# A change to a kernel

A Trainium2 kernel in raw Bass. Each change is traced through the code before it is run; then its result is given, and at the end why.

## The inputs

From the reference program:

~~~python
kernel_name = 'mk_macaron_d1_jaxref_r8_813a41'
~~~

The reference program's inputs, by name, type and shape:

~~~text
L0_attn_x: float32 [16, 512, 128]
L0_attn_Wq: float32 [128, 128]
L0_attn_bq: float32 [128]
L0_attn_Wk: float32 [128, 128]
L0_attn_bk: float32 [128]
L0_attn_Wv: float32 [128, 128]
L0_attn_bv: float32 [128]
L0_attn_Wo: float32 [128, 128]
L0_attn_bo: float32 [128]
L0_attn_head_mask: float32 [16]
L0_ffn_gate_w: float32 [8, 128]
L0_ffn_w_gate: float32 [8, 128, 176]
L0_ffn_w_up: float32 [8, 128, 176]
L0_ffn_w_down: float32 [8, 176, 128]
L0_ffn_sw_gate: float32 [128, 352]
L0_ffn_sw_up: float32 [128, 352]
L0_ffn_sw_down: float32 [352, 128]
~~~

## The kernel

This version passes the check below. Parts that the changes do not touch are left out, as marked.

~~~python
import concourse.bass as bass
from concourse import mybir
from contextlib import ExitStack
F32 = mybir.dt.float32
F32R = mybir.dt.float32r
BF16 = mybir.dt.bfloat16
U32 = mybir.dt.uint32
I32 = mybir.dt.int32
ALU = mybir.AluOpType
ACT = mybir.ActivationFunctionType
AX = mybir.AxisListType
P = 128
D = 128
# ... lines 14 to 16 left out
S = 512
NT = S // P
NB = 16
NT2 = 2 * NT
# ... lines 21 to 26 stand in the diff
NBLK = 2 * NB * S // BLK + SPARE
CAP = NB * S + BLK
RW = D + 4
UPS = 3 * P
WCOLS = 2 * UPS + 4 * P
HEADS, HD = 16, 8
QUAD = 4
NQ = HEADS // QUAD
COLS = 32
PRODUCTS = ((0, 0), (0, 1), (1, 0))
ROWS = P // QUAD
# ... lines 38 to 42 left out
EPS = 1e-5
TOPK_EPS = 1e-20
SCALE = 2.5
# ... lines 46 to 50 left out
class Turn:
    def __init__(self, j, k):
        self.j, self.k, self.par = j, k, k % 2
# ... lines 54 to 56 left out
    def half(self, per, more=0):
        const = (self.k // 2) * per + more
        return const if isinstance(self.j, int) else self.j * per + const
    def step(self, n):
        return Turn(self.j, self.k + n)
    def of(self, dram):
        return dram[self.k] if isinstance(self.j, int) else dram[self.j * 2 + self.k]
def need(eng, sem, value):
    if isinstance(value, int) and value <= 0:
        return
    eng.wait_ge(sem, value)
# ... lines 68 to 70 left out
class Setup:
    OWN = 4
    LATE = 11
    def __init__(self, nc, ctx, w, dram, weights, mid):
        self.nc, self.w, self.dram, self.weights = nc, w, dram, weights
        sb = lambda name, shape, dt=F32: ctx.enter_context(nc.sbuf_tensor(name, shape, dt))
        sem = lambda name: nc.alloc_semaphore(name=name)
# ... lines 78 to 90 left out
        last, low, pack = swidth(STILES - 1), UPS, self.pack
# ... lines 92 to 98 left out
        for at, full in ((0, self.own_gate), (P, self.own_up)):
            self.splits.append((self.own_loaded, 64, full[:, :, 0:P], pack[:, :, at:at + P], pack[:, :, low + at:low + at + P]))
        for at, full in ((2 * P, self.own_gate), (2 * P + 64, self.own_up)):
            self.splits.append((self.own_loaded, 64, full[:, :, P:F], pack[:, :, at:at + REST],
                                pack[:, :, low + at:low + at + REST]))
        at = 2 * UPS
# ... lines 105 to 134 left out
        last = swidth(STILES - 1)
# ... lines 136 to 162 left out
    def high(self, act, n):
        for i in self.which(n):
            loaded, value, full, high, _ = self.splits[i]
# ... lines 166 to 181 left out
        for at in (2 * P + REST, 2 * P + 64 + REST):
# ... lines 183 to 193 left out
        self.stats = sb("stats", [P, NT, 6])
        self.mean_sum, self.mean_diff, self.m2 = sb("mean_sum", [P, NT]), sb("mean_diff", [P, NT]), sb("m2", [P, NT])
        self.mean, self.diff2, self.var_within = sb("mean", [P, NT]), sb("diff2", [P, NT]), sb("var_within", [P, NT])
        self.var_eps, self.rstd = sb("var_eps", [P, NT]), sb("rstd", [P, NT])
def statistics(nc, dve, x_of, n, collected, stats_done, var_ready, applied, steps_applied):
    V = nc.vector
    STEPS = 3
    def norm_stats(b):
        dve.wait_ge(collected, b.count(1, 1))
        for t in range(NT):
            last = V.bn_stats(n.stats[:, t, :], x_of(b)[:, t, :])
        last.then_inc(stats_done, 1)
    def norm_var(b):
        even_mean, even_m2, odd_mean, odd_m2 = (n.stats[:, :, i] for i in (1, 2, 4, 5))
        dve.wait_ge(stats_done, b.count(STEPS, 1))
        V.tensor_tensor(n.mean_sum[:], even_mean, odd_mean, ALU.add)
        V.tensor_tensor(n.mean_diff[:], even_mean, odd_mean, ALU.subtract)
        V.tensor_tensor(n.m2[:], even_m2, odd_m2, ALU.add).then_inc(stats_done, 1)
        dve.wait_ge(stats_done, b.count(STEPS, 2))
        need(dve, applied, b.count(steps_applied))
        V.tensor_scalar(n.mean[:], n.mean_sum[:], 0.5, None, ALU.mult)
        V.scalar_tensor_tensor(n.diff2[:], n.mean_diff[:], 0.25, n.mean_diff[:], ALU.mult, ALU.mult)
        V.tensor_scalar(n.var_within[:], n.m2[:], 1.0 / D, EPS, ALU.mult, ALU.add).then_inc(stats_done, 1)
        dve.wait_ge(stats_done, b.count(STEPS, 3))
        V.tensor_tensor(n.var_eps[:], n.diff2[:], n.var_within[:], ALU.add).then_inc(var_ready, 1)
    return norm_stats, norm_var
class AttentionFront:
    NORM_STEPS = 3
    PACK_DMA = (2 * len(PRODUCTS) + MAX_PARTS) * 16
    def __init__(self, nc, ctx, w, stream, results, slots):
        self.nc, self.w = nc, w
        sb = lambda n, shape, dt=F32: ctx.enter_context(nc.sbuf_tensor(f"attn_{n}", shape, dt))
        sem = lambda n: ctx.enter_context(nc.semaphore(f"attn_{n}"))
        pair = lambda make, n, *a: [make(f"{n}{i}", *a) for i in range(2)]
        self.stream, self.both = stream, pair(sb, "both", [P, NT, 2, D])
# ... lines 229 to 235 left out
        self.stats_done, self.var_ready, self.norm_step = sem("stats_done"), sem("var_ready"), sem("norm_step")
# ... lines 237 to 239 left out
        self.x_bank_filled, self.x_bank_drained = sem("x_bank_filled"), sem("x_bank_drained")
# ... lines 241 to 256 left out
    def pack_block(self, sp, b, o, c):
        part = PRODUCTS[c][o == "k"]
# ... lines 259 to 323 left out
    def values(self, dve, bank, b, n):
        w = self.w
        dve.wait_ge(self.x_bank_filled, n + 1)
        self.nc.vector.tensor_tensor(w.values[b.par][:, :, :, 0:HD],
                                     bank[:].rearrange("p (t h d) -> p t h d", t=NT, d=HD),
                                     w.bv[:].rearrange("p (h d) -> p h d", d=HD).unsqueeze(1)
                                     .to_broadcast([P, NT, HEADS, HD]), ALU.add).then_inc(self.x_bank_drained, 1)
# ... lines 331 to 340 left out
        self.z, self.tanh, self.first, self.second = wide("z"), wide("tanh"), wide("first"), wide("second")
        self.exps, self.scores, self.place = wide("exps"), wide("scores"), wide("place")
        self.first_ranks, self.second_ranks = wide("first_ranks"), wide("second_ranks")
        self.by_first, self.by_second = wide("by_first"), wide("by_second")
        self.denominator, self.inverse = wide("denominator"), wide("inverse")
        self.second_rank, self.total_inv, self.sum2_inv = narrow("second_rank"), narrow("total_inv"), narrow("sum2_inv")
        self.top, self.top2, self.total = narrow("top"), narrow("top2"), narrow("total")
        self.score1, self.score2, self.sum2, self.sum2_eps = (narrow(n) for n in ("score1", "score2", "sum2", "sum2_eps"))
        self.chosen = sb("chosen", [P, NT2, E], BF16)
        self.sent = sb("sent", [P, E])
        self.so_far = sb("so_far", [P, E], BF16)
def dispatch(nc, name, w, mid, queue, start=None, sent=None):
    LAG, AHEAD = 2, 3
    with ExitStack() as ctx:
        sb = lambda n, shape, dt=F32: ctx.enter_context(nc.sbuf_tensor(f"{name}_{n}", shape, dt))
# ... lines 356 to 368 stand in the diff
        xt_high, xt_low = ring(sb, "xt_high", 3, [P, 2, S], F32R), ring(sb, "xt_low", 3, [P, 2, S], F32R)
        silu = ring(sb, "silu", 2, [P, S])
# ... lines 371 to 376 left out
        after, passed = sb("after", [P, NBLK, E]), sb("passed", [P, NBLK, E])
# ... lines 378 to 384 left out
        moved, measured = sem("moved"), sem("measured")
        var_ready, rstd_ready, shift_ready = sem("var_ready"), sem("rstd_ready"), sem("shift_ready")
        normed, x_turned, xt_copied, xt_high_ready, xt_low_ready = (sem(n) for n in (
            "normed", "x_turned", "xt_copied", "xt_high_ready", "xt_low_ready"))
        logits_ready, z_ready, tanh_ready, routed = (sem(n) for n in ("logits_ready", "z_ready", "tanh_ready", "routed"))
        chosen_ready, ranked, rows_ready = sem("chosen_ready"), sem("ranked"), sem("rows_ready")
        so_far_ready = sem("so_far_ready")
        scattered = ring(sem, "scattered", XRING)
        gate_ready, up_ready, silu_ready, gated_ready = (sem(n) for n in (
            "gate_ready", "up_ready", "silu_ready", "gated_ready"))
# ... lines 395 to 401 stand in the diff
        block = ctx.enter_context(nc.Block())
        @block.sync
        def _(sp):
            if start:
                start.load(sp)
            sp.dma_start(queue.rows[E * CAP:E * CAP + SPARE * BLK, :], queue.pad[E * BLK:(E + SPARE) * BLK, :]).then_inc(padded, 16)
# ... lines 408 to 410 left out
            for e in range(E):
                at = sp.value_load(queue.pads_from[0:1, e:e + 1], min_val=0, max_val=E * CAP - BLK)
                sp.dma_start(queue.rows[bass.ds(at, BLK), :], queue.pad[e * BLK:(e + 1) * BLK, :]).then_inc(padded, 16)
# ... lines 414 to 421 stand in the diff
        def _(pe):
            def three(out, weights, high, low, start, stop):
# ... lines 424 to 448 left out
            def turn_x(k):
                pe.wait_ge(normed, k + 1)
                need(pe, xt_copied, k)
                for t in range(NT):
                    at = k % 2 * NT + t
                    last = nc.tensor.transpose(p_turn[:, t * P:(t + 1) * P], rows[k // 2 % XRING][:, at, 0:D], w.ident[:])
                last.then_inc(x_turned, 1)
            def logits(j):
                pe.wait_ge(xt_copied, 2 * j + 2)
                need(pe, rows_ready, j)
                for t in range(NT2):
                    half, cols = t // NT, slice(t % NT * P, (t % NT + 1) * P)
                    last = nc.tensor.matmul(p_route[:, t * E:(t + 1) * E], xt[j % 2][:, half, cols], w.gate_w[:],
                                            start=True, stop=True)
                last.then_inc(logits_ready, 1)
            def rank(j):
                pe.wait_ge(chosen_ready, j + 1)
                need(pe, so_far_ready, j + 1 - BEGUN)
                ones = g.chosen[:].rearrange("p t e -> p (t e)")
                out = p_route[:, 0:NT2 * E]
                nc.tensor.matmul(out, w.earlier[:], ones, start=True, stop=False)
                for t in range(1, NT2):
                    nc.tensor.matmul(p_route[:, t * E:NT2 * E], w.ones[:], ones[:, 0:(NT2 - t) * E], start=False, stop=False)
                nc.tensor.matmul(out, w.ones[:], g.so_far[:].unsqueeze(1).to_broadcast([P, NT2, E]),
                                 start=False, stop=True).then_inc(ranked, 1)
# ... lines 474 to 502 left out
        def _(act):
# ... lines 504 to 513 left out
            def y_copy(k):
                act.wait_ge(down_done, (k + 1) * STILES)
                need(act, y_turned, k)
# ... lines 517 to 523 stand in the diff
                    at = batch_of(k) * NT + t
                    last = nc.scalar.activation(rows[j % XRING][:, k % 2 * NT + t, 0:D], mid[:, at, :], ACT.Identity,
                                                bias=moment["shift"][:, at:at + 1], scale=moment["rstd"][:, at:at + 1])
                last.then_inc(normed, 1)
            def name_rows(j):
                nc.scalar.activation(rows[j % XRING][:, :, D], w.token[:, order[j] * NT2:(order[j] + 1) * NT2], ACT.Copy)\
# ... lines 530 to 573 left out
        def _(pool):
            def root(j):
                here = slice(order[j] * NT2, (order[j] + 1) * NT2)
                pool.wait_ge(var_ready, j + 1)
                nc.gpsimd.tensor_tensor(moment["rstd"][:, here], moment["var_eps"][:, here], w.minus_half[:], ALU.pow)\
                    .then_inc(rstd_ready, 1)
            if start:
# ... lines 581 to 588 stand in the diff
                pool.wait_ge(rows_ready, j + 1)
                pool.wait_ge(moved, j + 1)
                for t in range(NT2):
                    for choice in range(2):
                        nc.gpsimd.indirect_dma_start(
                            queue.rows, bass.IndirectOffsetOnAxis(ap=queue.slots[:, order[j], choice, t:t + 1], axis=0),
                            rows[j % XRING][:, t, :], None).then_inc(scattered[j % XRING], 16)
        @block.vector
        def _(dve):
            V = nc.vector
            STEPS = 3
            def norm(j):
                here = slice(order[j] * NT2, (order[j] + 1) * NT2)
# ... lines 602 to 606 left out
                last.then_inc(measured, 1)
                even_mean, even_m2, odd_mean, odd_m2 = (stats[:, here, i] for i in (1, 2, 4, 5))
                dve.wait_ge(measured, j * STEPS + 1)
                V.tensor_tensor(m["mean_sum"], even_mean, odd_mean, ALU.add)
                V.tensor_tensor(m["mean_diff"], even_mean, odd_mean, ALU.subtract)
                V.tensor_tensor(m["m2"], even_m2, odd_m2, ALU.add).then_inc(measured, 1)
                dve.wait_ge(measured, j * STEPS + 2)
                V.tensor_scalar(m["mean"], m["mean_sum"], 0.5, None, ALU.mult)
                V.scalar_tensor_tensor(m["diff2"], m["mean_diff"], 0.25, m["mean_diff"], ALU.mult, ALU.mult)
                V.tensor_scalar(m["var_within"], m["m2"], 1.0 / D, EPS, ALU.mult, ALU.add).then_inc(measured, 1)
                dve.wait_ge(measured, j * STEPS + 3)
                V.tensor_tensor(m["var_eps"], m["diff2"], m["var_within"], ALU.add).then_inc(var_ready, 1)
# ... lines 619 to 635 left out
            def add_shared(k):
                dve.wait_ge(y_turned, k + 1)
                here = mid[:, batch_of(k) * NT:(batch_of(k) + 1) * NT, :]
# ... lines 639 to 648 left out
            steps = [0]
            def step(instruction):
                instruction.then_inc(routed, 1)
                steps[0] += 1
                dve.wait_ge(routed, steps[0])
            def route(j, part):
                z, z2, is_second, first_rank = wide(1), wide(2), wide(3), narrow(0)
                scores, denominator, inverse = g.scores[:], g.denominator[:], g.inverse[:]
                second_rank, total_inv, sum2_inv = g.second_rank[:], g.total_inv[:], g.sum2_inv[:]
                rank = w.rank[:, 0:1, :].to_broadcast([P, NT2, E])
                here = rows[j % XRING]
# ... lines 660 to 715 left out
            def block_table():
# ... lines 717 to 736 left out
                places = queue.places[:].rearrange("p j c t -> p (j c t)")
# ... lines 738 to 745 left out
                table(V.tensor_reduce(moved_row[:], beyond[:], AX.X, ALU.add))
                V.tensor_tensor(queue.found_at[:].rearrange("p j c t -> p (j c t)"), places, moved_row[:], ALU.add)
# ... lines 748 to 750 left out
                start.masks(dve)
# ... lines 752 to 758 stand in the diff
                for s in range(2 * STILES):
# ... lines 760 to 779 left out
                        shift(j + 3)
# ... lines 781 to 789 stand in the diff
        sem = lambda n: ctx.enter_context(nc.semaphore(f"sent_{n}"))
        self.moment, self.stats, self.g = Moments(sb), sb("stats", [P, TOKENS, 6]), Gate(nc, ctx, "sent")
        self.rows = [sb(f"rows{i}", [P, NT2, RW]) for i in range(2)]
        self.centred, self.xt = sb("centred", [P, NT, D]), sb("xt", [P, 2, S])
        self.measured, self.var_ready, self.norm_step, self.normed = (sem(n) for n in (
            "measured", "var_ready", "norm_step", "normed"))
        self.exps_ready, self.routed, self.placed = sem("exps_ready"), sem("routed"), sem("placed")
        self.chosen_ready, self.so_far_ready, self.rows_ready = sem("chosen_ready"), sem("so_far_ready"), sem("rows_ready")
        self.scattered = [sem(f"scattered{i}") for i in range(2)]
        self.steps, self.places = 0, 0
    def clear(self, dve):
# ... lines 801 to 823 stand in the diff
        G.tensor_tensor(self.centred[:], front.stream[:, self.here(k), :], m["mean"].unsqueeze(2).to_broadcast([P, NT, D]),
                        ALU.subtract).then_inc(self.norm_step, 1)
        G.tensor_tensor(m["rstd"], m["var_eps"], self.w.minus_half[:, 0:NT], ALU.pow).then_inc(self.norm_step, 1)
        pool.wait_ge(self.norm_step, 2 * k + 2)
        need(pool, self.scattered[j % 2], SCATTERS * 16 * (j // 2))
        G.tensor_tensor(self.rows[j % 2][:, k % 2 * NT:(k % 2 + 1) * NT, 0:D], self.centred[:],
                        m["rstd"].unsqueeze(2).to_broadcast([P, NT, D]), ALU.mult).then_inc(self.normed, 1)
    def turn(self, pe, bank, k, n):
        pe.wait_ge(self.normed, k + 1)
        pe.wait_ge(self.x_bank_drained, n)
        for t in range(NT):
            last = self.nc.tensor.transpose(bank[:, t * P:(t + 1) * P], self.rows[k // 2 % 2][:, k % 2 * NT + t, 0:D],
                                            self.w.ident[:])
        last.then_inc(self.x_bank_filled, 1)
    def copy(self, act, bank, k, n):
        act.wait_ge(self.x_bank_filled, n + 1)
        self.nc.scalar.activation(self.xt[:, k % 2, :], bank[:], ACT.Copy).then_inc(self.x_bank_drained, 1)
    def logits(self, pe, bank, n):
        pe.wait_ge(self.x_bank_drained, n)
        for t in range(NT2):
            half, cols = t // NT, slice(t % NT * P, (t % NT + 1) * P)
            last = self.nc.tensor.matmul(bank[:, t * E:(t + 1) * E], self.xt[:, half, cols], self.w.gate_w[:],
                                         start=True, stop=True)
        last.then_inc(self.x_bank_filled, 1)
    def rank(self, pe, bank, j, n):
        matmul, g = self.nc.tensor.matmul, self.g
        pe.wait_ge(self.chosen_ready, j + 1)
        pe.wait_ge(self.so_far_ready, j + 1)
        pe.wait_ge(self.x_bank_drained, n)
        ones, out = g.chosen[:].rearrange("p t e -> p (t e)"), bank[:, 0:NT2 * E]
        matmul(out, self.w.earlier[:], ones, start=True, stop=False)
        for t in range(1, NT2):
            matmul(bank[:, t * E:NT2 * E], self.w.ones[:], ones[:, 0:(NT2 - t) * E], start=False, stop=False)
        matmul(out, self.w.ones[:], g.so_far[:].unsqueeze(1).to_broadcast([P, NT2, E]), start=False, stop=True)\
            .then_inc(self.x_bank_filled, 1)
    def exponentials(self, act, n):
        act.wait_ge(self.x_bank_drained, n + 1)
        self.nc.scalar.activation(self.g.exps[:], self.g.z[:], ACT.Exp).then_inc(self.exps_ready, 1)
    def route(self, dve, bank, queue, j, part, n):
        V, g, w = self.nc.vector, self.g, self.w
        per_token = lambda a: a.unsqueeze(2).to_broadcast([P, NT2, E])
# ... lines 865 to 918 stand in the diff
                            w.region[:].unsqueeze(1).to_broadcast([P, NT2, E]), ALU.add).then_inc(self.x_bank_drained, 1)
# ... lines 920 to 939 stand in the diff
        self.rows, self.results, self.weights, self.pad = rows, results, weights, pad
# ... lines 941 to 943 left out
        self.slots, self.places = sb("slots", [P, NPAIR, 2, NT2], U32), sb("places", [P, NPAIR, 2, NT2])
        self.found_at = sb("found_at", [P, NPAIR, 2, NT2], U32)
def experts(nc, name, w, queue, fills=(), in_place=False):
    with ExitStack() as ctx:
        sb = lambda n, shape, dt=F32: ctx.enter_context(nc.sbuf_tensor(f"{name}_{n}", shape, dt))
        pb = lambda n, shape=(P, S): ctx.enter_context(nc.psum_tensor(f"{name}_{n}", list(shape), F32))
        sem = lambda n: nc.alloc_semaphore(name=f"{name}_{n}")
        ring = lambda make, n, count, *a: [make(f"{n}{i}", *a) for i in range(count)]
        rows = ring(sb, "rows", 4, [P, NT, RW])
# ... lines 953 to 964 left out
        p_x = ring(pb, "p_x", 2)
# ... lines 966 to 974 left out
        sent = ring(sem, "sent", 3)
# ... lines 976 to 978 left out
        def _(sp):
# ... lines 980 to 1006 left out
        def _(pe):
# ... lines 1008 to 1018 left out
            def down(i):
                of, at = own[i % 3], 2 * UPS
# ... lines 1021 to 1056 left out
        def _(act):
# ... lines 1058 to 1103 left out
        def _(dve):
# ... lines 1105 to 1108 left out
            def meta(i):
                rank_of, here = queue.rank_of[:, i:i + 1], rows[i % 4]
# ... lines 1111 to 1158 left out
def collect(nc, name, mid, queue, dst):
    with ExitStack() as ctx:
        sb = lambda n, shape, dt=F32: ctx.enter_context(nc.sbuf_tensor(f"{name}_{n}", shape, dt))
        sem = lambda n: ctx.enter_context(nc.semaphore(f"{name}_{n}"))
        ring = lambda make, n, count, *a: [make(f"{n}{i}", *a) for i in range(count)]
        RING = 8
# ... lines 1165 to 1167 left out
        added, out_ready = sem("added"), sem("out_ready")
# ... lines 1169 to 1173 left out
        def _(sp):
# ... lines 1175 to 1178 left out
        def _(act):
# ... lines 1180 to 1184 left out
        def _(pool):
# ... lines 1186 to 1191 left out
        def _(dve):
# ... lines 1193 to 1195 left out
def attention(nc, w, front, sent, queue):
    UNITS = NQ * NT
    AHEAD = 8
    PAIRS = 2 * UNITS
    RING = 4 * QUAD
# ... lines 1201 to 1203 left out
    with ExitStack() as ctx:
        sb = lambda n, shape, dt=F32: ctx.enter_context(nc.sbuf_tensor(f"attn_{n}", shape, dt))
        pb = lambda n, shape=(P, S): ctx.enter_context(nc.psum_tensor(f"attn_{n}", list(shape), F32))
        sem = lambda n: ctx.enter_context(nc.semaphore(f"attn_{n}"))
# ... lines 1208 to 1212 left out
        exps = [sb(f"exps{i}", [P, 2, S]) for i in range(RING // 2)]
# ... lines 1214 to 1219 left out
        p_x = pb("p_x")
        packed, PACK_DMA = front.packed, front.PACK_DMA
        x_bank_filled, x_bank_drained = front.x_bank_filled, front.x_bank_drained
        max_tile, max_read, max_split = sem("max_tile"), sem("max_read"), sem("max_split")
        max_packed = pair(sem, "max_packed")
        exp_tile, exp_ready, pv_done = sem("exp_tile"), sem("exp_ready"), sem("pv_done")
        o_copied, sums_inverted = sem("o_copied"), sem("sums_inverted")
# ... lines 1227 to 1233 stand in the diff
            missing = [(k, X_USES.index(u)) for k, names in absent.items() for u in names]
            return b.count(len(X_USES), len(FIRST_USES) + at - sum(m < (b.k, at) for m in missing))
        order = [("max", 0, n) for n in range(2 * AHEAD)]
        for k in range(NB):
# ... lines 1238 to 1242 left out
        place = {pair_of_scores: at for at, pair_of_scores in enumerate(order)}
        def score_bank(kind, b, n):
            return p_score[place[kind, b.k, n] % len(p_score)]
        def bank_free(pe, kind, b, n):
            at = place[kind, b.k, n] - len(p_score)
            if at >= 0:
                before, k, m = order[at]
                pe.wait_ge({"max": max_read, "exp": exp_ready}[before], k * PAIRS + m + 1)
        block = ctx.enter_context(nc.Block())
        @block.sync
        def _(sp):
# ... lines 1254 to 1268 left out
        def _(pe):
            def score_exp(b, u, half):
# ... lines 1271 to 1273 left out
                for i in range(2):
                    j = 2 * half + i
                    rows = slice(j * ROWS, (j + 1) * ROWS)
# ... lines 1277 to 1281 left out
            def score_max(b, u, half):
# ... lines 1283 to 1285 left out
                for j in HALVES[half]:
                    rows = slice(j * ROWS, (j + 1) * ROWS)
# ... lines 1288 to 1307 left out
            def turn_max(b, g, n):
                pe.wait_ge(max_split, b.count(MAX_SPLIT * NQ, MAX_SPLIT * (g + 1)))
                pe.wait_ge(x_bank_drained, n)
# ... lines 1311 to 1313 left out
            def turn_o(b, g, n):
                pe.wait_ge(o_copied, b.count(NQ, g + 1))
                pe.wait_ge(x_bank_drained, n)
# ... lines 1317 to 1320 left out
            def turn_norm(n):
                pe.wait_ge(x_bank_drained, n)
# ... lines 1323 to 1325 left out
            def project_out(n):
                pe.wait_ge(x_bank_drained, n)
# ... lines 1328 to 1331 left out
            def batch(b, is_first, is_last):
                a, c = b.step(-1), b.step(1)
                for u in range(UNITS):
                    if u % NT == 0:
                        g = u // NT
                        pe.wait_ge(max_packed[g % 2], b.count(MAX_DMA * NQ // 2, MAX_DMA * (g // 2 + 1)))
                    ahead, v = (b, u + AHEAD) if u + AHEAD < UNITS else (c, u + AHEAD - UNITS)
                    if v == 0 and there(ahead):
                        pe.wait_ge(packed[ahead.par], ahead.half(PACK_DMA, PACK_DMA))
                    for half in range(2):
# ... lines 1342 to 1348 stand in the diff
                        elif u > 0:
                            times_values(b, u - 1)
# ... lines 1351 to 1364 stand in the diff
                    turn_max(b, 1, uses(b, "m1"))
                if is_first:
# ... lines 1367 to 1416 left out
        def _(act):
            def copy_max(b, g, n):
                act.wait_ge(x_bank_filled, n + 1)
                need(act, max_packed[g % 2], b.count(MAX_DMA * NQ // 2, MAX_DMA * (g // 2)))
                nc.scalar.activation(max_rows[g % 2][:], p_x[0:QUAD * MAX_PARTS * NT, 0:P], ACT.Copy)\
                    .then_inc(x_bank_drained, 1)
# ... lines 1423 to 1427 left out
            def copy_o(b, g, turned):
                act.wait_ge(pv_done, b.count(UNITS, (g + 1) * NT))
                need(act, x_bank_filled, turned)
                nc.scalar.activation(o_raw[g % 2][:], p_o[:], ACT.Copy).then_inc(o_copied, 1)
            def copy_ot(n):
                act.wait_ge(x_bank_filled, n + 1)
                nc.scalar.activation(ot[:], p_x[:], ACT.Copy).then_inc(x_bank_drained, 1)
            def batch(b, is_first, is_last):
                for u in range(UNITS):
                    for half in range(2):
                        exponential(b, 2 * u + half)
                        pieces(b, u, half, is_first)
# ... lines 1440 to 1451 stand in the diff
                        front.x_split(act, uses(b, "o3"))
                    if now == (3, 1):
                        front.operand(act, p_x, c, "q", w.bq, uses(b, "norm"))
                        front.operand_high(act, c, "q", uses(b, "norm"))
                    if now == (4, 1):
# ... lines 1457 to 1500 left out
        def _(pool):
            G = nc.gpsimd
            def split_max(b, g, turned):
                out = max_parts[g % 2]
                pool.wait_ge(max_read, b.count(2 * UNITS, 2 * NT * (g + 1)))
                need(pool, x_bank_filled, turned)
                G.tensor_tensor(out[:, 0, :, :], neg_max[g % 2][:], w.zeros[:], ALU.add).then_inc(max_split, 1)
                pool.wait_ge(max_split, b.count(MAX_SPLIT * NQ, MAX_SPLIT * g + 1))
                G.tensor_tensor(out[:, 1, :, :], neg_max[g % 2][:], out[:, 0, :, :].bitcast(F32), ALU.subtract)\
                    .then_inc(max_split, 1)
            def pack_max(b, g, drained):
                pool.wait_ge(x_bank_drained, drained)
                n = QUAD * NT
                for m in range(MAX_PARTS):
# ... lines 1515 to 1521 stand in the diff
            def batch(b, is_first, is_last):
                a, c, e, d = b.step(-1), b.step(1), b.step(2), b.step(3)
                split_max(b, 1, 0 if is_first else uses(a, "m3") + 1)
                if there(d):
                    front.fetch(pool, d, 0, 4)
# ... lines 1527 to 1534 stand in the diff
                    front.centre(pool, e)
                    front.root(pool, e)
                    front.scale(pool, e, uses(b, "o3") + 1 if is_first else uses(a, "x") + 1)
                if is_first:
                    front.operand_low(pool, c, "q")
                    front.operand_low(pool, c, "k")
# ... lines 1541 to 1564 stand in the diff
                    pack_max(c, 0, uses(b, "m0") + 1)
                if there(e):
# ... lines 1567 to 1569 left out
            begin, second, third = Turn(0, 0), Turn(0, 1), Turn(0, 2)
# ... lines 1571 to 1590 left out
        def _(dve):
# ... lines 1592 to 1595 left out
            def take_max(b, u, half):
                g, t = divmod(u, NT)
                n = 2 * u + half
                dve.wait_ge(max_tile, b.count(2 * UNITS, n + 1))
# ... lines 1600 to 1607 left out
            def normalise(b, g, n):
                quads = p_x[:].rearrange("p (t h c) -> p t h c", t=NT, c=COLS)
                dve.wait_ge(x_bank_filled, n + 1)
                V.reciprocal(sums_inv[:], quads[:, :, :, HD]).then_inc(sums_inverted, 1)
                dve.wait_ge(sums_inverted, b.count(NQ, g + 1))
                out = o_norm[:, :, g * QUAD * HD:(g + 1) * QUAD * HD].rearrange("p t (h d) -> p t h d", d=HD)
# ... lines 1614 to 1630 stand in the diff
                V.tensor_tensor(front.x_of(b), p_x[:].rearrange("p (t d) -> p t d", d=D), front.x_of(b),
                                ALU.add).then_inc(x_bank_drained, 1)
            def batch(b, is_first, is_last):
                c = b.step(1)
                for u in range(UNITS):
# ... lines 1636 to 1661 left out
            begin, second, third, end = Turn(0, 0), Turn(0, 1), Turn(0, 2), Turn(0, NB - 1)
# ... lines 1663 to 1667 left out
            for u in range(AHEAD):
                for half in range(2):
                    take_max(begin, u, half)
                if u == 1:
                    front.collect(dve, V.tensor_tensor, second)
                    norm_stats(second)
                    norm_var(second)
                if u == AHEAD - 1:
# ... lines 1676 to 1683 stand in the diff
        sb = lambda name, shape, dt=F32: ctx.enter_context(nc.sbuf_tensor(name, shape, dt))
        both = lambda name, shape: [sb(f"{name}_high", shape, F32R), sb(f"{name}_low", shape, F32R)]
# ... lines 1686 to 1691 left out
        self.rank = sb("rank", [P, NT, E])
        self.ident = sb("ident", [P, P])
        self.earlier, self.ones = sb("earlier", [P, P], BF16), sb("ones", [P, P], BF16)
        self.token, self.region = sb("token", [P, TOKENS]), sb("region", [P, E])
# ... lines 1696 to 1707 left out
def program(nc, dram, out):
    internal = lambda name, shape: nc.dram_tensor(name, shape, F32, kind="Internal").ap()
    weights = internal("own_weights", [E, P, WCOLS])
    rows = [internal(f"rows{i}", [E * CAP + SPARE * BLK, RW]) for i in range(2)]
    results = [internal("results0", [NBLK * BLK, D]), internal("results1", [2 * NB * S + (E + SPARE) * BLK, D])]
    y = out.rearrange("b s d -> (b s) d")
    with ExitStack() as ctx:
        w = Weights(nc, ctx)
        stream = ctx.enter_context(nc.sbuf_tensor("stream", [P, TOKENS, D], F32))
# ... lines 1717 to 1721 left out
        sent = Sent(nc, ctx, w)
# ... lines 1723 to 1733 left out
def kernel(**inputs):
# ... lines 1735 to 1745 left out
    rows = lambda a: np.broadcast_to(np.asarray(a, np.float32), (P,) + np.shape(a))
# ... lines 1747 to 1758 left out
    for at in (0, 64):
# ... lines 1760 to 1771 left out
~~~

## The check

Each version is built for the chip and then run in the instruction-level simulator with its race detector on. The run must end, and the outputs must be finite and agree with the reference within bounds. A version can fail by a data race, a semaphore race, a deadlock, NaN or inf, wrong values, a read of memory that it has not written, or a refusal by the build. The simulator fills memory that was never written with NaN and refuses most reads of bytes that still belong to an earlier tile. The race detector takes semaphore waits and drains, with what follows from them, as order. Queue order serves between TensorE's matmuls and transposes, except in the row-tile case below; on another engine it does not order a compute instruction's write after an earlier compute instruction's read, whatever the distance. It also counts as data races, when nothing orders them, two engines on one PSUM bank and 32-partition quadrant, reads included; two matmuls from different row tiles of one tiling mode into one bank and quadrant; and two Pool instructions in which different Q7 cores both read or both write the same 16 partitions, the cores being counted from each operand's start partition. A wait on an engine's compute instruction covers its earlier compute instructions. Most reads of SBUF or PSUM bytes last written under another tensor's name are refused, padding included.

## Change 1, to the kernel above

~~~diff
--- before.py
+++ after.py
@@ -21,6 +21,8 @@
 NPAIR = NB // 2
 TOKENS = NB * NT
 XRING = 3
+NSENT = 3
+SPACED = 4
 SCATTERS = 2 * NT2
 BLK = NT * P
 SPARE = E - 1
@@ -356,13 +358,14 @@
         pb = lambda n, shape=(P, S): ctx.enter_context(nc.psum_tensor(f"{name}_{n}", list(shape), F32))
         sem = lambda n: nc.alloc_semaphore(name=f"{name}_{n}")
         ring = lambda make, n, count, *a: [make(f"{n}{i}", *a) for i in range(count)]
-        order = range(NPAIR) if sent is None else (NPAIR - 1,) + tuple(range(NPAIR - 1))
-        ROUTED = NPAIR if sent is None else 1
+        order = tuple(range(NPAIR)) if sent is None else tuple(range(NSENT, NPAIR)) + tuple(range(NSENT))
+        ROUTED = NPAIR if sent is None else NPAIR - NSENT
         BEGUN = 0 if sent is None else 1
         moment, stats, g = (Moments(sb), sb("stats", [P, TOKENS, 6]), Gate(nc, ctx, name)) if sent is None else \
             (sent.moment, sent.stats, sent.g)
         moment = moment.of
         batch_of = lambda k: 2 * order[k // 2] + k % 2
+        shifts_until = lambda j: j + 1 if sent is None else 1 if j == 0 else min(j + 2, ROUTED + 1)
         uses_of = lambda i, until: len([j for j in range(min(until, ROUTED)) if j % XRING == i])
         rows = ring(sb, "rows", XRING, [P, NT2, RW])
         xt = ring(sb, "xt", 2, [P, 2, S])
@@ -395,7 +398,7 @@
         high_ready, low_ready, down_done = sem("high_ready"), sem("low_ready"), sem("down_done")
         y_copied, y_turned, mid_ready = sem("y_copied"), sem("y_turned"), sem("mid_ready")
         counted, tabled, table_ready = sem("counted"), sem("tabled"), sem("table_ready")
-        padded, late = sem("padded"), sem("late")
+        padded = sem("padded")
         TILES_ALL = NB * STILES
         shared_pair = lambda j: 0 <= j < NPAIR
         routed_pair = lambda j: 0 <= j < ROUTED
@@ -414,8 +417,6 @@
             sp.wait_ge(padded, 16 * (E + 1))
             for i in range(XRING):
                 need(sp, scattered[i], SCATTERS * 16 * uses_of(i, ROUTED))
-            if sent is not None:
-                sp.wait_ge(late, SCATTERS * 16)
             if start:
                 start.wait_stored(sp)
         @block.tensor
@@ -517,7 +518,7 @@
                 nc.scalar.activation(yt[:], p_y[k % 2][:], ACT.Copy).then_inc(y_copied, 1)
             def norm_apply(k):
                 j = k // 2
-                act.wait_ge(shift_ready, j + 1 if sent is None else min(j + 1, 2))
+                act.wait_ge(shift_ready, shifts_until(j))
                 need(act, scattered[j % XRING], SCATTERS * 16 * uses_of(j % XRING, j))
                 need(act, x_turned, 2 * (j - XRING) + 2)
                 for t in range(NT):
@@ -581,8 +582,6 @@
                 start.clear(pool)
             for j in range(min(AHEAD, ROUTED)):
                 root(j)
-            if sent is not None:
-                sent.scatter(pool, queue, NPAIR - 2, 0, SCATTERS, late)
             for j in range(ROUTED):
                 if j > 0 and j + AHEAD - 1 < ROUTED:
                     root(j + AHEAD - 1)
@@ -752,7 +751,7 @@
             if sent is None:
                 V.memset(g.so_far[:], 0.0).then_inc(so_far_ready, 1)
             else:
-                before = slice(0, (NPAIR - 1) * NT2)
+                before = slice(0, NSENT * NT2)
                 V.scalar_tensor_tensor(moment["shift"][:, before], moment["mean"][:, before], -1.0,
                                        moment["rstd"][:, before], ALU.mult, ALU.mult).then_inc(shift_ready, 1)
             for j in range(-2, NPAIR + 1):
@@ -781,9 +780,15 @@
                     if (j, s) == (ROUTED - 1, 1):
                         block_table()
 class Sent:
-    ROUTE = {(0, 1): 0, (1, 1): 1, (3, 1): 2, (5, 0): 3, (5, 1): 4, (7, 0): 5, (8, 1): 6, (9, 1): 7, (10, 0): 8, (11, 0): 9,
-             (11, 1): 10}
-    PLACE = {(0, 0): 1, (1, 0): 2, (1, 1): 3}
+    STEPS = 6
+    MEASURE = ((5, 0), (5, 1), (8, 0), (8, 1), (9, 0))
+    ROUTE = ((2, 0, 1), (2, 1, 0), (2, 1, 1), (2, 5, 0), (2, 5, 1), (2, 8, 0), (2, 8, 1), (2, 9, 0), (2, 11, 0), (2, 11, 1),
+             (3, 8, 0), (3, 8, 1), (3, 9, 0), (3, 11, 0), (3, 11, 1), (3, 12, 0), (3, 12, 1))
+    PLACE = ((2, NQ * NT - 1, 1), (3, 0, 0), (3, 0, 1), (3, 1, 0), (3, 1, 1), (3, 5, 0))
+    def at(self, k):
+        return [(j, k - SPACED * j - 1) for j in range(NSENT) if 0 <= k - SPACED * j - 1 < self.STEPS]
+    def side(self, k):
+        return any(step in (1, 2) for _, step in self.at(k))
     def __init__(self, nc, ctx, w):
         self.nc, self.w = nc, w
         sb = lambda n, shape, dt=F32: ctx.enter_context(nc.sbuf_tensor(f"sent_{n}", shape, dt))
@@ -801,23 +806,27 @@
         self.nc.vector.memset(self.g.so_far[:], 0.0).then_inc(self.so_far_ready, 1)
     def here(self, k):
         return slice(k * NT, (k + 1) * NT)
-    def statistics(self, dve, front, k):
-        for t in range(k * NT, (k + 1) * NT):
-            last = self.nc.vector.bn_stats(self.stats[:, t, :], front.stream[:, t, :])
-        last.then_inc(self.measured, 1)
-    def variance(self, dve, k):
+    def moments_of(self, dve, front, k, part, added):
         V, m = self.nc.vector, {n: a[:, self.here(k)] for n, a in self.moment.of.items()}
         even_mean, even_m2, odd_mean, odd_m2 = (self.stats[:, self.here(k), i] for i in (1, 2, 4, 5))
-        dve.wait_ge(self.measured, 3 * k + 1)
-        V.tensor_tensor(m["mean_sum"], even_mean, odd_mean, ALU.add)
-        V.tensor_tensor(m["mean_diff"], even_mean, odd_mean, ALU.subtract)
-        V.tensor_tensor(m["m2"], even_m2, odd_m2, ALU.add).then_inc(self.measured, 1)
-        dve.wait_ge(self.measured, 3 * k + 2)
-        V.tensor_scalar(m["mean"], m["mean_sum"], 0.5, None, ALU.mult)
-        V.scalar_tensor_tensor(m["diff2"], m["mean_diff"], 0.25, m["mean_diff"], ALU.mult, ALU.mult)
-        V.tensor_scalar(m["var_within"], m["m2"], 1.0 / D, EPS, ALU.mult, ALU.add).then_inc(self.measured, 1)
-        dve.wait_ge(self.measured, 3 * k + 3)
-        V.tensor_tensor(m["var_eps"], m["diff2"], m["var_within"], ALU.add).then_inc(self.var_ready, 1)
+        if part < 2:
+            dve.wait_ge(self.x_bank_drained, added)
+            for t in range(k * NT + part * NT // 2, k * NT + (part + 1) * NT // 2):
+                last = V.bn_stats(self.stats[:, t, :], front.stream[:, t, :])
+            last.then_inc(self.measured, 1)
+        if part == 2:
+            dve.wait_ge(self.measured, 4 * k + 2)
+            V.tensor_tensor(m["mean_sum"], even_mean, odd_mean, ALU.add)
+            V.tensor_tensor(m["mean_diff"], even_mean, odd_mean, ALU.subtract)
+            V.tensor_tensor(m["m2"], even_m2, odd_m2, ALU.add).then_inc(self.measured, 1)
+        if part == 3:
+            dve.wait_ge(self.measured, 4 * k + 3)
+            V.tensor_scalar(m["mean"], m["mean_sum"], 0.5, None, ALU.mult)
+            V.scalar_tensor_tensor(m["diff2"], m["mean_diff"], 0.25, m["mean_diff"], ALU.mult, ALU.mult)
+            V.tensor_scalar(m["var_within"], m["m2"], 1.0 / D, EPS, ALU.mult, ALU.add).then_inc(self.measured, 1)
+        if part == 4:
+            dve.wait_ge(self.measured, 4 * k + 4)
+            V.tensor_tensor(m["var_eps"], m["diff2"], m["var_within"], ALU.add).then_inc(self.var_ready, 1)
     def normalise(self, pool, front, k):
         G, m, j = self.nc.gpsimd, {n: a[:, self.here(k)] for n, a in self.moment.of.items()}, k // 2
         pool.wait_ge(self.var_ready, k + 1)
@@ -865,54 +874,62 @@
         rank = w.rank[:, 0:1, :].to_broadcast([P, NT2, E])
         z2, is_second = g.scores[:], g.place[:]
         first_rank, here = g.score1[:], self.rows[j % 2]
+        need(dve, self.routed, self.steps)
         def step(instruction):
             instruction.then_inc(self.routed, 1)
             self.steps += 1
-            dve.wait_ge(self.routed, self.steps)
         if part == 0:
             logits = bank[:, 0:NT2 * E].rearrange("p (t e) -> p t e", e=E)
             dve.wait_ge(self.x_bank_filled, n + 1)
             need(dve, self.exps_ready, j)
             step(V.tensor_reduce(g.top[:], logits, AX.X, ALU.max))
+            dve.wait_ge(self.routed, self.steps)
             V.tensor_tensor(g.z[:], logits, per_token(g.top[:]), ALU.subtract).then_inc(self.x_bank_drained, 1)
         if part == 1:
             dve.wait_ge(self.x_bank_drained, n + 1)
             step(V.scalar_tensor_tensor(g.first_ranks[:], g.z[:], 0.0, rank, ALU.is_equal, ALU.mult))
+        if part == 2:
             step(V.tensor_reduce(first_rank, g.first_ranks[:], AX.X, ALU.max))
-        if part == 2:
+        if part == 3:
             step(V.tensor_tensor(g.first[:], rank, per_token(first_rank), ALU.is_equal))
+        if part == 4:
             step(V.scalar_tensor_tensor(z2, g.first[:], -3e38, g.z[:], ALU.mult, ALU.add))
-        if part == 3:
+        if part == 5:
             step(V.tensor_reduce(g.top2[:], z2, AX.X, ALU.max))
+        if part == 6:
             step(V.tensor_tensor(is_second, z2, per_token(g.top2[:]), ALU.is_equal))
-        if part == 4:
+        if part == 7:
             step(V.tensor_tensor(g.second_ranks[:], is_second, rank, ALU.mult))
+        if part == 8:
             step(V.tensor_reduce(g.second_rank[:], g.second_ranks[:], AX.X, ALU.max))
-        if part == 5:
+        if part == 9:
             step(V.tensor_tensor(g.second[:], rank, per_token(g.second_rank[:]), ALU.is_equal))
+            dve.wait_ge(self.routed, self.steps)
             V.tensor_tensor(g.chosen[:], g.first[:], g.second[:], ALU.add).then_inc(self.chosen_ready, 1)
-        if part == 6:
+        if part == 10:
             dve.wait_ge(self.exps_ready, j + 1)
             V.tensor_reduce(g.total[:], g.exps[:], AX.X, ALU.add)
-            step(V.tensor_tensor(g.by_second[:], g.exps[:], g.second[:], ALU.mult))
-        if part == 7:
-            step(V.tensor_reduce(g.score2[:], g.by_second[:], AX.X, ALU.add))
+            step(V.tensor_tensor(g.scores[:], g.exps[:], g.second[:], ALU.mult))
+        if part == 11:
+            step(V.tensor_reduce(g.score2[:], g.scores[:], AX.X, ALU.add))
+        if part == 12:
             step(V.scalar_tensor_tensor(g.sum2[:], g.total[:], TOPK_EPS, g.score2[:], ALU.mult, ALU.add))
-        if part == 8:
+        if part == 13:
             step(V.tensor_scalar(g.sum2_eps[:], g.sum2[:], 1.0, None, ALU.add))
+        if part == 14:
             step(V.reciprocal(g.sum2_inv[:], g.sum2_eps[:]))
-        if part == 9:
+        if part == 15:
             V.tensor_scalar(here[:, :, D + 2], g.sum2_inv[:], 0.5 * SCALE, None, ALU.mult)
-            V.scalar_tensor_tensor(here[:, :, D + 3], g.score2[:], 0.5 * SCALE, g.sum2_inv[:], ALU.mult, ALU.mult)
-        if part == 10:
+            step(V.scalar_tensor_tensor(here[:, :, D + 3], g.score2[:], 0.5 * SCALE, g.sum2_inv[:], ALU.mult, ALU.mult))
+        if part == 16:
             V.tensor_copy(here[:, :, D + 1], g.second_rank[:])
-            step(V.tensor_copy(here[:, :, D], w.token[:, j * NT2:(j + 1) * NT2]))
+            V.tensor_copy(here[:, :, D], w.token[:, j * NT2:(j + 1) * NT2]).then_inc(self.rows_ready, 1)
     def place(self, dve, bank, queue, j, part, n):
         V, g, w = self.nc.vector, self.g, self.w
+        need(dve, self.placed, self.places)
         def step(instruction):
             instruction.then_inc(self.placed, 1)
             self.places += 1
-            dve.wait_ge(self.placed, self.places)
         if part == 0:
             dve.wait_ge(self.x_bank_filled, n + 1)
             V.tensor_tensor(g.place[:], bank[:, 0:NT2 * E].rearrange("p (t e) -> p t e", e=E),
@@ -920,20 +937,22 @@
             step(V.tensor_reduce(g.sent[:], g.chosen[:].rearrange("p t e -> p e t"), AX.X, ALU.add))
         if part == 1:
             V.tensor_tensor(g.so_far[:], g.so_far[:], g.sent[:], ALU.add).then_inc(self.so_far_ready, 1)
-            V.tensor_tensor(g.by_first[:], g.place[:], g.first[:], ALU.mult)
+            step(V.tensor_tensor(g.by_first[:], g.place[:], g.first[:], ALU.mult))
+        if part == 2:
             step(V.tensor_tensor(g.by_second[:], g.place[:], g.second[:], ALU.mult))
-        if part == 2:
-            V.tensor_reduce(queue.places[:, j, 0, :], g.by_first[:], AX.X, ALU.add)
+        if part == 3:
+            step(V.tensor_reduce(queue.places[:, j, 0, :], g.by_first[:], AX.X, ALU.add))
+        if part == 4:
             step(V.tensor_reduce(queue.places[:, j, 1, :], g.by_second[:], AX.X, ALU.add))
-        if part == 3:
+        if part == 5:
             V.tensor_copy(queue.slots[:, j], queue.places[:, j]).then_inc(self.rows_ready, 1)
-    def scatter(self, pool, queue, j, first, last, done):
-        pool.wait_ge(self.rows_ready, j + 1)
+    def scatter(self, pool, queue, j, first, last):
+        pool.wait_ge(self.rows_ready, 2 * (j + 1))
         for n in range(first, last):
             t, choice = divmod(n, 2)
             self.nc.gpsimd.indirect_dma_start(
                 queue.rows, bass.IndirectOffsetOnAxis(ap=queue.slots[:, j, choice, t:t + 1], axis=0),
-                self.rows[j % 2][:, t, :], None).then_inc(done, 16)
+                self.rows[j % 2][:, t, :], None).then_inc(self.scattered[j % 2], 16)
 class Queue:
     def __init__(self, nc, ctx, name, rows, results, weights, pad):
         sb = lambda n, shape, dt=F32: ctx.enter_context(nc.sbuf_tensor(f"{name}_{n}", shape, dt))
@@ -1227,7 +1246,9 @@
         bias_ready = sem("bias_ready")
         def there(b, n=0):
             return not isinstance(b.j, int) or b.k + n < NB
-        absent = {0: ("first", "last"), 1: ("first", "last"), NB - 2: ("x", "q", "k"), NB - 1: ("v", "x", "q", "k", "m0")}
+        absent = {k: () if sent.side(k) else ("first", "last") for k in range(NB)}
+        absent[NB - 2] += ("x", "q", "k")
+        absent[NB - 1] += ("v", "x", "q", "k", "m0")
         last_uses = len(FIRST_USES) + NB * len(X_USES) - sum(map(len, absent.values()))
         def uses(b, name):
             at = X_USES.index(name)
@@ -1342,7 +1363,7 @@
                         score_exp(b, u, half)
                         if there(ahead):
                             score_max(ahead, v, half)
-                        if half == 0 and b.k >= 2:
+                        if half == 0:
                             send_pieces(b, u)
                         if half == 0:
                             pieces(b, u, is_first, is_last)
@@ -1351,14 +1372,15 @@
                         elif not is_first:
                             times_values(a, UNITS - 1)
             def send_pieces(b, u):
-                if u == 0 and b.par == 0:
-                    sent.turn(pe, p_x, b.k - 2, uses(b, "first"))
-                if u == 0 and b.par == 1:
-                    sent.logits(pe, p_x, uses(b, "first"))
-                if u == UNITS - 1 and b.par == 0:
-                    sent.turn(pe, p_x, b.k - 1, uses(b, "last"))
-                if u == UNITS - 1 and b.par == 1:
-                    sent.rank(pe, p_x, (b.k - 3) // 2, uses(b, "last"))
+                for j, step in sent.at(b.k):
+                    if (step, u) == (1, 0):
+                        sent.turn(pe, p_x, 2 * j, uses(b, "first"))
+                    if (step, u) == (1, UNITS - 1):
+                        sent.turn(pe, p_x, 2 * j + 1, uses(b, "last"))
+                    if (step, u) == (2, 0):
+                        sent.logits(pe, p_x, uses(b, "first"))
+                    if (step, u) == (2, UNITS - 1):
+                        sent.rank(pe, p_x, j, uses(b, "last"))
             def pieces(b, u, is_first, is_last):
                 a, c, e = b.step(-1), b.step(1), b.step(2)
                 if u == 1:
@@ -1440,12 +1462,13 @@
             def pieces(b, u, half, is_first):
                 a, c, e = b.step(-1), b.step(1), b.step(2)
                 now = (u, half)
-                if b.k >= 2 and b.par == 0 and now == (0, 1):
-                    sent.copy(act, p_x, b.k - 2, uses(b, "first"))
-                if b.k >= 2 and b.par == 0 and now == (UNITS - 1, 1):
-                    sent.copy(act, p_x, b.k - 1, uses(b, "last"))
-                if b.k >= 2 and b.par == 1 and now == (4, 0):
-                    sent.exponentials(act, uses(b, "first"))
+                for j, step in sent.at(b.k):
+                    if (step, now) == (1, (0, 1)):
+                        sent.copy(act, p_x, 2 * j, uses(b, "first"))
+                    if (step, now) == (1, (UNITS - 1, 1)):
+                        sent.copy(act, p_x, 2 * j + 1, uses(b, "last"))
+                    if (step, now) == (2, (4, 0)):
+                        sent.exponentials(act, uses(b, "first"))
                 if is_first:
                     if now == (2, 1):
                         front.x_copy(act, p_x, c, uses(b, "o3"))
@@ -1515,7 +1538,10 @@
                     nc.gpsimd.dma_start(pack["q"][b.par][max_row(m):P:ROWS, g, :].bitcast(F32),
                                   max_rows[g % 2][m * n:(m + 1) * n, :]).then_inc(max_packed[g % 2], 16)
             def send(b, first, last):
-                sent.scatter(pool, queue, (b.k - 4) // 2, first, last, sent.scattered[(b.k - 4) // 2 % 2])
+                for j, step in sent.at(b.k):
+                    if step >= 4:
+                        before = (step - 4) * NT2
+                        sent.scatter(pool, queue, j, before + first, before + last)
             def add_bias(b):
                 G.tensor_tensor(front.x_of(b), front.x_of(b), w.bo[:].unsqueeze(1).to_broadcast([P, NT, D]),
                                 ALU.add).then_inc(bias_ready, 1)
@@ -1527,8 +1553,6 @@
                 pack_max(b, 1, uses(b, "m1") + 1)
                 if there(d):
                     front.fetch(pool, d, 4, 6 if b.par == 0 else 5)
-                if b.k >= 4 and b.par == 1:
-                    send(b, 8, 10)
                 if is_first:
                     front.x_rest(pool, c)
                 if there(e):
@@ -1541,24 +1565,22 @@
                 split_max(b, 2, uses(a, "m0") + 1 if not is_first else FIRST_USES.index("m0") + 1)
                 add_bias(b)
                 pack_max(b, 2, uses(b, "m2") + 1)
-                if b.k >= 4:
-                    send(b, *((0, 4), (10, 14))[b.par])
+                send(b, 0, 3)
                 split_max(b, 3, uses(b, "m1") + 1)
-                if b.k >= 4:
-                    send(b, *((4, 6), (14, 16))[b.par])
+                send(b, 3, 6)
                 if there(d):
                     front.fetch(pool, d, *((6, 8), (5, 7))[b.par])
                 pack_max(b, 3, uses(b, "m3") + 1)
                 if there(e):
                     front.x_rest(pool, e)
-                if 1 <= b.k <= 2 * (NPAIR - 1):
-                    sent.normalise(pool, front, b.k - 1)
+                for j, step in sent.at(b.k):
+                    if step < 2:
+                        sent.normalise(pool, front, 2 * j + step)
                 if there(c):
                     split_max(c, 0, uses(b, "m2") + 1)
                 if there(e):
                     front.operand_low(pool, e, "q")
-                if b.k >= 4 and b.par == 0:
-                    send(b, 6, 8)
+                send(b, 6, 8)
                 if there(d) and b.par == 1:
                     front.fetch(pool, d, 7, 8)
                 if there(c):
@@ -1614,17 +1636,14 @@
                 V.tensor_tensor(out, quads[:, :, :, 0:HD], sums_inv[:].unsqueeze(3)
                                 .to_broadcast([P, NT, QUAD, HD]), ALU.mult).then_inc(x_bank_drained, 1)
             def send_pieces(b, now):
-                if 1 <= b.k <= 2 * (NPAIR - 1):
-                    if now == (8, 0):
-                        sent.statistics(dve, front, b.k - 1)
-                    if now == (9, 0):
-                        sent.variance(dve, b.k - 1)
-                if b.k >= 3 and b.par == 1 and now in sent.ROUTE:
-                    sent.route(dve, p_x, queue, (b.k - 3) // 2, sent.ROUTE[now], uses(b, "first"))
-                if b.k >= 3 and b.par == 1 and now == (UNITS - 1, 1):
-                    sent.place(dve, p_x, queue, (b.k - 3) // 2, 0, uses(b, "last"))
-                if b.k >= 4 and b.par == 0 and now in sent.PLACE:
-                    sent.place(dve, p_x, queue, (b.k - 4) // 2, sent.PLACE[now], 0)
+                for j, step in sent.at(b.k):
+                    if step < 2:
+                        for part in [p for p, at in enumerate(sent.MEASURE) if at == now]:
+                            sent.moments_of(dve, front, 2 * j + step, part, uses(b, "out") + 1)
+                    for part in [p for p, at in enumerate(sent.ROUTE) if at == (step, *now)]:
+                        sent.route(dve, p_x, queue, j, part, uses(b, "first"))
+                    for part in [p for p, at in enumerate(sent.PLACE) if at == (step, *now)]:
+                        sent.place(dve, p_x, queue, j, part, uses(b, "last") if step == 2 else 0)
             def residual(b, n):
                 dve.wait_ge(x_bank_filled, n + 1)
                 dve.wait_ge(bias_ready, b.count(1, 1))
@@ -1676,8 +1695,6 @@
                     front.collect(dve, V.tensor_tensor, third)
             every_batch(dve, batch)
             normalise(end, NQ - 1, last_uses)
-            for part in (1, 2, 3):
-                sent.place(dve, p_x, queue, NPAIR - 2, part, 0)
             residual(end, last_uses + 2)
 class Weights:
     def __init__(self, nc, ctx):
~~~

### Trace

1. Hunks in order.
 - Constants `NSENT = 3`, `SPACED = 4`.
 - `dispatch`: `order`, `ROUTED` and a new `shifts_until`. With `sent`, order is (3,4,5,6,7,0,1,2) and ROUTED is 5 (it was 1).
 - `late` goes: the semaphore, its wait on sp, and the pool call that scattered pair 6.
 - `norm_apply` waits `shift_ready` by `shifts_until`. The early shift covers slots 0 to 23.
 - `Sent`: new `STEPS`, `MEASURE`, `ROUTE`, `PLACE`, `at`, `side`. `statistics` and `variance` become `moments_of` with a wait on `x_bank_drained`.
 - `route` has 17 parts and `place` six, each waiting on entry instead of after each step. Part 10 writes `g.scores` instead of `g.by_second`. `rows_ready` rises twice per pair.
 - `attention`: `absent`, PE/ACT/Pool/DVE `send_pieces`, `send`, and the tail `place` calls removed.

2. The schedule by hand. `at(k)` keeps 0 <= k-4j-1 < 6. Pair 0 has k=1..6, pair 1 has k=5..10, pair 2 has k=9..14. At k=5 the list is [(0,4),(1,0)]; at k=6, [(0,5),(1,1)]; at k=10, [(1,5),(2,1)]. At k=0 and 15 it is empty. `side` is true at k=2,3,6,7,10,11. Two pairs never both have a step in {1,2,3}, so route and place never interleave between pairs.

3. Do the p_x uses match `absent`? For side batches "first" and "last" stay. Step 1 fills both by `turn`, drained by ACT `copy` at (0,1) and (15,1). Step 2 fills by `logits` and `rank`, drained by route part 0 at (2,0,1) and place part 0 at (2,15,1). Each kept use has one fill and one drain; elsewhere both are absent. k=14 and 15 keep them through `+=`, and `last_uses` is summed from the same table. The counts agree.

4. `moments_of` counts: parts 0 to 3 each add one to `measured`, so four per batch. Waits: 4k+2, 4k+3, 4k+4. For k=0 these are 2, 3, 4; for k=5, 22, 23, 24. The bn_stats ranges are [4k,4k+2) and [4k+2,4k+4). Batch indices run 0..5 in order. `var_ready` rises once per batch and `normalise` waits k+1.

5. Can the new wait `uses(b, "out") + 1` at (5,0) stop DVE? That drain is `residual`, issued by DVE itself, so it must be issued before (5,0). Its call is in left-out lines. The neighbours shown help: ACT handles the "norm" use at (3,1) and has a further stage at (4,1), and no send part stands in units 2 to 4. That suggests the residual is there. The line itself is not printed; nothing printed shows it later.

6. Does deferring the waits in `route` leave a hazard? `need(dve, self.routed, self.steps)` opens every part, so each part follows all earlier steps. Inside part 0, `z` reads `top` after an explicit wait. Part 9's `chosen` also waits. Part 10's two instructions are independent. Part 15's two read `sum2_inv` and `score2`, both finished. Part 1 waits `x_bank_drained` n+1 for z. Part 10 overwrites `g.scores` (z2), last read in part 6, whose step was counted. These orders hold by waits, not by DVE queue position.

7. Write-after-read across pairs: `first` and `second` are read by place parts 1 and 2, with no `routed` increment. Parts 10 to 16 follow place 0 to 5 on the queue ((3,8,0) after (3,5,0)), and a wait on a later DVE instruction covers earlier ones; the next pair's parts wait those steps. `exps` is rewritten by ACT after the next pair's z, which is later on DVE than part 16. That closes through `act.wait_ge(self.x_bank_drained, n + 1)`.

8. `place`: part 0 overwrites `g.place` (also is_second, read in part 7). The wait `x_bank_filled` n+1 comes from `rank`, which waits `chosen_ready`, issued after part 7. The `so_far` write in part 1 follows the PE read by the same fill. Parts 2 to 5 each wait all of `placed`: five steps per pair, 15 in all. Part 5 reads both places after part 4's step.

9. `rank` at PE u=15 waits `chosen_ready`, now at DVE (11,1). DVE there needs PE only as far as unit 11's scores, so no cycle shows. `so_far_ready`: clear gives 1, pairs give 2, 3, 4; rank waits 1, 2, 3.

10. Scatter: pair 0 at k=5 takes n=0..8 in pieces (0,3),(3,6),(6,8), at k=6 n=8..16. So 16 DMAs, 256 counts. `rows_ready` is 2 after (3,12,1) of k=4, and the pool waits 2(j+1)=2; pair 2 waits 6 at k=13, met at k=12. Row fields: parts 15 and 16 precede the last increment. `normalise` of pair 2 at k=9 waits `scattered[0]` 256, met by k=6's DMAs. The tail columns D.. written by DVE at k=12 come after that wait through normed, turn, copy and logits.

11. `centred` is rewritten by Pool for the next batch. Between k=1 and k=2, the turn at k=2 u=0 waits normed, and DVE's (5,0) wait on a later drain of the same bank puts `var_ready` after it. The read and the new write are ordered.

12. Dispatch shifts. Increments: shift(0), then the `before` shift, then `shift(j + 3)` from j=-2, that is shift(1) onwards. Needs: j=0 wants 1, j=1 wants 3, j=4 wants 6, j=5..7 want min(j+2,6)=6. The old form wanted 1 then 2, which agrees with shift(0) being first. Slots 0..23 (pairs 0..2) and 24..63 (pairs 3..7) do not overlap.

13. With ROUTED=5 the ring of three turns: `uses_of(0,3)`=1, final `uses_of` values 2, 2, 1, so sp waits 512, 512, 256. Pool roots: 0,1,2 first, then root(3) at j=1, root(4) at j=2, as in the other dispatch with ROUTED=8. `rank(j)` waits `so_far_ready` j: 0..4. `block_table` follows j=4. Names come from `order[j]`.

14. Who waits for the sent scatters of pairs 1 and 2 before the experts read the rows? Totals are `scattered[0]` 512 and `scattered[1]` 256; formerly 768 each. No printed line waits their semaphores finally. Any final wait for these totals would be in left-out lines, and a fixed 768 there would hang. That stays open, without a printed fault.

15. Legality and space: no new buffer. New operands reuse fp32 SBUF tiles on VectorE; only the logits and place bank reads touch PSUM, unchanged. `NQ` and `NT` are defined before `Sent`.

16. Weighing: no printed line gives a failure. The riskiest new access is bn_stats at (5,0) on the residual's stream bytes; `dve.wait_ge(self.x_bank_drained, added)` closes the race. The remaining risk is a hang, from an unseen residual position or an unseen final scatter count. The forecast is a pass.

Verdict before the run: it passes the check (chance of passing: 75 in 100).

### Result

The version passed the check. It also gave the right result on a Trainium2 chip.

## Why change 1 passed

A near version failed with a data race:

~~~text
RaceCondition: Single-core race (core 0)
READ(stream) without proper synchronization with prior op WRITE(stream) which is DVE instruction #1031, but this READ is only synchronized with DVE instructions through #1029.
Prior Instruction I-17390 : DVE TensorTensor wait:S[attn_bias_ready]>=1 out=[dt.float32@stream_set:[[8192, 128], [1, 512]]] in=[dt.float32@attn_p_x_set:[[512, 128], [1, 512]], dt.float32@stream_set:[[8192, 128], [1, 512]]] op=AluOpType.add  update:S[attn_x_bank_drained]++1
Current Instruction I-17393 : DVE BNStats out=[dt.float32@sent_stats_set:[[384, 128], [1, 6]]] in=[dt.float32@stream_set:[[8192, 128], [1, 128]]] 
~~~

From that version to this one:

~~~diff
--- before.py
+++ after.py
@@ -807,8 +807,9 @@
     def here(self, k):
         return slice(k * NT, (k + 1) * NT)
-    def moments_of(self, dve, front, k, part):
+    def moments_of(self, dve, front, k, part, added):
         V, m = self.nc.vector, {n: a[:, self.here(k)] for n, a in self.moment.of.items()}
         even_mean, even_m2, odd_mean, odd_m2 = (self.stats[:, self.here(k), i] for i in (1, 2, 4, 5))
         if part < 2:
+            dve.wait_ge(self.x_bank_drained, added)
             for t in range(k * NT + part * NT // 2, k * NT + (part + 1) * NT // 2):
                 last = V.bn_stats(self.stats[:, t, :], front.stream[:, t, :])
@@ -1639,5 +1640,5 @@
                     if step < 2:
                         for part in [p for p, at in enumerate(sent.MEASURE) if at == now]:
-                            sent.moments_of(dve, front, 2 * j + step, part)
+                            sent.moments_of(dve, front, 2 * j + step, part, uses(b, "out") + 1)
                     for part in [p for p, at in enumerate(sent.ROUTE) if at == (step, *now)]:
                         sent.route(dve, p_x, queue, j, part, uses(b, "first"))
~~~

The change moves the statistics of the residual stream from `(8, 0)` to `(5, 0)` and `(5, 1)`. `residual` adds the `p_x` bank into `front.x_of(b)` on VectorE and ends with `.then_inc(x_bank_drained, 1)`. `V.bn_stats` reads the same `stream` bytes on the same engine soon afterwards.

The deciding rule is that VectorE's queue does not make a read after a write safe. The message applies it, and the Trainium skill's VectorE page says the same of trn2.

The near version lacks `dve.wait_ge(self.x_bank_drained, added)`. Its message names the pair: the TensorTensor I-17390, which updates `attn_x_bank_drained`, and the BNStats I-17393. The write is DVE instruction #1031, and the read is synchronized only through #1029. This version passes `uses(b, "out") + 1` and waits for that count before the first `bn_stats`, so the residual has finished.

In the passing kernel `statistics` had no such wait at `(8, 0)`. Likely a left-out wait between the residual and unit 8 covered it; which one is not printed.

The trace in hindsight. Step 5 found the new wait and step 16 named the deciding access and its line; the near version's message confirms that pair.

Step 5 placed the residual before `(5, 0)` from neighbouring units, a guess since its call is left out. The message's order, I-17390 before I-17393, bears it out there.

Step 9 rested on an unprinted DVE batch body and step 12 on an unprinted `shift(0)` call and the unprinted condition around `shift(j + 3)`; the simulator and chip results agree with both.

Step 14's totals recount to 512 and 256, formerly 768 each. No final wait for these totals is printed: the pass excludes a stale 768 wait that hangs and a race the simulator reports, but shows no line.

To carry over. When a VectorE read is moved closer to the VectorE instruction that writes its bytes, check for a semaphore wait on that write, since program order on that engine does not supply it.
